# A change to a kernel

A Trainium2 kernel in Tile. Each change is traced through the code before it is run; then its result is given, and at the end why.

## The inputs

From the reference program:

~~~python
kernel_name = 'mk_gnn_preln_d1_gnn_r8_719f78'
~~~

The reference program's inputs, by name, type and shape:

~~~text
x: float32 [12500, 128]
src: int32 [212500]
dst: int32 [212500]
edge_attr_128: float32 [212500, 128]
edge_weight1: float32 [212500, 1]
L0_gnn_Wq: float32 [128, 128]
L0_gnn_bq: float32 [128]
L0_gnn_Wk: float32 [128, 128]
L0_gnn_bk: float32 [128]
L0_gnn_Wv: float32 [128, 128]
L0_gnn_bv: float32 [128]
L0_gnn_Wo: float32 [128, 128]
L0_gnn_bo: float32 [128]
L0_gnn_lam: float32 []
~~~

## The kernel

This version passes the check below. Parts that the changes do not touch are left out, as marked.

~~~python
from contextlib import ExitStack
import concourse.bass as bass
import concourse.tile as tile
from concourse import mybir
from concourse._compat import with_exitstack
F32 = mybir.dt.float32
BF = mybir.dt.bfloat16
I32 = mybir.dt.int32
AF = mybir.ActivationFunctionType
ALU = mybir.AluOpType
AX = mybir.AxisListType
PSUM = bass.MemoryType.PSUM
DRAM = bass.MemoryType.DRAM
HEADS = 8
# ... lines 15 to 20 left out
def general_path(ctx: ExitStack, tc: tile.TileContext, x, src, dst, edge_attr,
                              edge_weight, Wq, bq, Wk, bk, Wv, bv, Wo, bo, lam, out):
    nc = tc.nc
    N, F = x.shape
    E = src.shape[0]
    P = 128
    NH = -(-N // P)
    NREST = N - (NH - 1) * P
    NPART, NFIN = 14, 7
    assert F == P and NH % NPART == 0 and NH % NFIN == 0
    J = E // P
# ... lines 32 to 38 left out
    R = 32
    LOG, ATT, DST = 24, 24, 25
    consts = ctx.enter_context(tc.tile_pool(name="consts", bufs=1))
# ... lines 42 to 52 left out
    nc.vector.tensor_scalar(ident_hi, ident, float(P), None, op0=ALU.mult)
# ... lines 54 to 57 left out
    slots = consts.tile([P, P], BF, name="slots")
    nc.gpsimd.iota(slots, pattern=[[1, P]], base=0, channel_multiplier=0,
                   allow_small_or_imprecise_dtypes=True)
# ... lines 61 to 87 left out
    with tc.tile_pool(name="wload", bufs=2) as wload, \
            tc.tile_pool(name="wps", bufs=2, space=PSUM) as wps:
# ... lines 90 to 105 left out
    with tc.tile_pool(name="prep", bufs=1) as prep:
# ... lines 107 to 135 left out
    with tc.tile_pool(name="node", bufs=2) as node, \
            tc.tile_pool(name="node_ps", bufs=2, space=PSUM) as node_ps, \
            tc.tile_pool(name="hist", bufs=4) as hist, \
            tc.tile_pool(name="hist_ps", bufs=1, space=PSUM) as hist_ps:
        for lo in range(0, NH, NPART):
# ... lines 141 to 149 left out
            for i in range(NPART):
# ... lines 151 to 153 left out
                h_ps = node_ps.tile([P, P], F32, name="h_ps")
# ... lines 155 to 157 left out
                qv_ps = node_ps.tile([P, 2, F], F32, name="qv_ps")
# ... lines 159 to 176 left out
        before = hist.tile([P, 1], F32, name="before", bufs=1)
        nc.vector.tensor_copy(before, before_ps)
        nc.vector.tensor_scalar(end, upto, before, None, op0=ALU.add)
        nc.vector.tensor_sub(start, end, degree)
    def to_rows(pool, at, shape, name):
        p = shape[0]
        a = pool.tile([P] + shape[1:], I32, name=name + "_a")
        b = pool.tile([P] + shape[1:], I32, name=name + "_b")
        c = pool.tile([P] + shape[1:], I32, name=name + "_c")
        nc.vector.tensor_scalar(a[:p], at, P - 1, 4, op0=ALU.bitwise_and, op1=ALU.logical_shift_left)
        nc.vector.tensor_scalar(b[:p], at, 7, C - 1, op0=ALU.logical_shift_right, op1=ALU.bitwise_and)
        nc.vector.tensor_scalar(c[:p], at, 11, 11, op0=ALU.logical_shift_right,
                                op1=ALU.logical_shift_left)
        nc.vector.tensor_tensor(a[:p], a[:p], b[:p], op=ALU.bitwise_or)
        nc.vector.tensor_tensor(a[:p], a[:p], c[:p], op=ALU.bitwise_or)
        return a
    with tc.tile_pool(name="work", bufs=3) as work, \
            tc.tile_pool(name="tables", bufs=3) as tables, \
            tc.tile_pool(name="edge_ps", bufs=1, space=PSUM) as edge_ps:
        whole = edge_attr[:J * P, :].rearrange("(p j) f -> p j f", p=P)
        table = start
        for j, nb, p in groups:
            ea = work.tile([P, B, F], F32, name="ea", bufs=4)
            if j < J:
                nc.sync.dma_start(ea, whole[:, j:j + nb, :])
# ... lines 202 to 225 left out
            at = work.tile([P, 2, B], F32, name="at")
# ... lines 227 to 230 left out
                same = work.tile([P, P], F32, name="same", bufs=2)
# ... lines 232 to 242 left out
            row = to_rows(work, place[:p, :nb], [p, nb], "row")
# ... lines 244 to 256 left out
            line = work.tile([P, B, R], F32, name="line")
# ... lines 258 to 263 left out
            for b in range(nb):
                put = nc.gpsimd.indirect_dma_start(
                    out=ordered, out_offset=bass.IndirectOffsetOnAxis(ap=row[:p, b:b + 1], axis=0),
                    in_=line[:p, b, :], in_offset=None)
                tc.declare_no_dep(put.ins, group="puts", reason="each edge has a row of its own")
                tc.add_to_no_dep_group("puts", put.ins)
    edges.release()
    W = 512
# ... lines 272 to 274 left out
    with tc.tile_pool(name="scan", bufs=2) as scan, \
            tc.tile_pool(name="scan_ps", bufs=2, space=PSUM) as scan_ps, \
            tc.tile_pool(name="back_ps", bufs=2, space=PSUM) as back_ps:
        last_d, last_m, last_den, last_num = None, None, None, None
        for s in range(NS):
            ls = scan.tile([P, 4, C, R], F32, name="ls", bufs=3)
            nc.sync.dma_start(ls.rearrange("p g c r -> p g (c r)"), lists[s])
            for c0 in range(0, C, NB):
# ... lines 283 to 314 left out
                keep = scan.tile([P, W], F32, name="keep")
                nc.scalar.activation(keep, fall, AF.Exp, scale=SCALE)
# ... lines 317 to 323 left out
                nc.vector.tensor_tensor_scan(den, keep, e, 0.0 if last_den is None else last_den,
                                             op0=ALU.mult, op1=ALU.add)
                nc.vector.tensor_tensor_scan(num, keep, ew, 0.0 if last_num is None else last_num,
# ... lines 327 to 330 left out
                for i, t in enumerate((m[:, 1:], den, num)):
# ... lines 332 to 338 left out
    with tc.tile_pool(name="ends", bufs=1) as ends, \
            tc.tile_pool(name="fin", bufs=2) as fin, \
            tc.tile_pool(name="fin_ps", bufs=2, space=PSUM) as fin_ps:
        valid = ends.tile([P, 4, NH], F32, name="valid")
        pen = ends.tile([P, 4, NH], F32, name="pen")
        spot = ends.tile([P, 4, NH], I32, name="spot")
        some = ends.tile([P, NH], F32, name="some")
        nc.vector.tensor_scalar(some, degree, 0.0, None, op0=ALU.is_gt)
        for g in range(4):
            s_g = fin.tile([P, NH], F32, name="s_g")
            e_g = fin.tile([P, NH], F32, name="e_g")
# ... lines 350 to 355 left out
        rows = to_rows(ends, spot, [P, 4, NH], "rows")
        for lo in range(0, NH, NFIN):
            st = fin.tile([P, NFIN, 4, 3 * R], F32, name="st", bufs=3)
            for i in range(NFIN):
                for g in range(4):
                    nc.gpsimd.indirect_dma_start(
                        out=st[:, i, g, :], out_offset=None, in_=states,
                        in_offset=bass.IndirectOffsetOnAxis(ap=rows[:, g, lo + i:lo + i + 1], axis=0))
            part = slice(lo, lo + NFIN)
            top = fin.tile([P, NFIN, LOG], F32, name="top")
# ... lines 366 to 373 left out
            sums = fin.tile([P, 2, NFIN, LOG], F32, name="sums")
            for g in range(4):
                w_g = fin.tile([P, NFIN, LOG], F32, name="w_g")
                nc.vector.tensor_sub(w_g, st[:, :, g, 0:LOG], top)
                nc.scalar.activation(w_g, w_g, AF.Exp, scale=SCALE)
                for i in range(2):
# ... lines 380 to 382 left out
                    else:
                        t_g = fin.tile([P, NFIN, LOG], F32, name="t_g")
# ... lines 385 to 388 left out
            score = fin.tile([P, NFIN, HEADS], F32, name="score")
            nc.vector.tensor_add(score, sums[:, 1, :, 0:HEADS], sums[:, 1, :, HEADS:2 * HEADS])
            nc.vector.tensor_add(score, score, sums[:, 1, :, 2 * HEADS:])
            nc.vector.tensor_mul(score, score,
                                 some[:, part, None].to_broadcast([P, NFIN, HEADS]))
            h = fin.tile([P, NFIN, F], F32, name="h")
            nc.vector.tensor_mul(h.rearrange("p n (h d) -> p (n h) d", d=DIM),
                                 v_sb[:, part, :].rearrange("p n (h d) -> p (n h) d", d=DIM),
                                 score.rearrange("p n h -> p (n h)")[:, :, None]
                                 .to_broadcast([P, NFIN * HEADS, DIM]))
            y = fin.tile([P, NFIN, F], F32, name="y")
            for i in range(0, NFIN, B):
# ... lines 401 to 404 left out
                hT = fin.tile([P, B, P], F32, name="hT")
# ... lines 406 to 410 left out
                o = fin.tile([P, B, F], F32, name="o")
# ... lines 412 to 420 left out
def ordered_path(ctx: ExitStack, tc: tile.TileContext, flag, x, src, dst, edge_attr, edge_weight,
                 Wq, bq, Wk, bk, Wv, bv, Wo, bo, lam, out):
    nc = tc.nc
    N, F = x.shape
    E = src.shape[0]
    P = 128
    NI = -(-N // P)
    NP = P * NI
    BE, JN = 512, 4
# ... lines 430 to 432 left out
    G = T - 1
    RB = 4
    RW = NB // RB
    RC = RB * BE
    EL = E - (NB - 1) * BE
    assert S * G + 1 == NB and NB % RB == 0 and EL % JN == 0
    W = 38
    K3 = 3 * W
    H3 = 3 * HEADS
    R = S * H3
    HEAD = 64
    NU, CU = NI // 2, 7
    CH = 2 * CU
    UN = 2 * P
    LAST = N // 2 - (NU - 1) * P
    assert NI % 2 == 0 and NU % CU == 0 and N % 2 == 0 and 96 <= LAST < P
    START, RATE, NEAR = round(G * BE * N / E), BE * N // E, 90
    PACE, CLOSE = BE * N / E, 60
# ... lines 451 to 453 left out
    assert all(abs(c - PACE * (s * G + FROM) - P / 2) < P / 2 - CLOSE for s, c in enumerate(CUTS))
    def parts_of(u):
        of = [(s, max(UN * u, BOUNDS[s]), min(UN * (u + 1), BOUNDS[s + 1])) for s in range(S)]
        return [(s, lo, hi) for s, lo, hi in of if lo < hi]
    def stored_at(u):
        of = parts_of(u)
# ... lines 460 to 474 left out
    consts = ctx.enter_context(tc.tile_pool(name="consts", bufs=1))
# ... lines 476 to 488 left out
    before = consts.tile([P, 1], F32, name="before")
# ... lines 490 to 511 left out
    end_bases = consts.tile([1, SP1], I32, name="end_bases")
# ... lines 513 to 517 left out
    gath = edges.enter_context(tc.tile_pool(name="gath", bufs=QQ))
    load = edges.enter_context(tc.tile_pool(name="load", bufs=2))
    pinned = {}
    def pin(inst):
        engine = str(inst.ins.engine)
        if engine in pinned:
            tc.add_manual_dep(inst.ins, pinned[engine], mybir.DependencyInfo(
                mybir.DependencyClass.NoSync, mybir.DependencyReason.DATA), reason="in order")
        pinned[engine] = inst.ins.name
        return inst
# ... lines 528 to 536 left out
    def fetch(t):
# ... lines 538 to 541 left out
        of = bass.AP(far_d.tensor, far_d.offset + lo, [[G * BE, S], [0, H3], [1, BE + 1]])
        pin(nc.sync.dma_start(far, of))
        at = [mybir.EngineType.SP] + [mybir.EngineType.Activation] * (t >= G - 2)
        loads, base_v[t] = nc.values_load_multi_w_load_instructions(
            bases[0:1, t:t + (S - 1) * G + 1:G], engines=at, min_val=0, max_val=N - 1,
            skip_runtime_bounds_check_because="the indices of nodes are below N")
# ... lines 548 to 553 left out
        at, part = block_rows(t)
# ... lines 555 to 557 left out
    def fetch_rows(t, of=range(S)):
# ... lines 559 to 562 left out
        for s in of:
            win = pin(nc.sync.dma_start(st[t]["win"][:, s, :],
                                        q3_table[bass.ds(base_v[t][s] * 3, K3), :]))
            apart(win, [term_stores[u] for u in units_of(s, t)])
    def units_of(s, t):
        at = PACE * (s * G + t)
# ... lines 569 to 571 left out
    def apart(inst, keep=()):
        tc.declare_no_dep(inst.ins, group="terms", keep=keep,
                          reason="rows of other nodes, as checked")
        tc.add_to_no_dep_group("terms", inst.ins)
    def put_terms(u, q3):
        put = pin(nc.sync.dma_start(
            q3_table[3 * u * UN:3 * (u + 1) * UN, :].rearrange("(p k) f -> p (k f)", k=6),
            q3.rearrange("p k t f -> p (k t f)")))
        apart(put)
        term_stores[u] = put.ins
# ... lines 582 to 594 left out
    def gather(g, of=range(JN), close=False):
        if g < end:
# ... lines 597 to 600 left out
            for j in of:
                at = raw_i[:, t, s, j:j + 1] if g < RAW else src_i[:, s * G + t, j:j + 1]
                rows = pin(nc.gpsimd.indirect_dma_start(
                    out=qq[:, j, :], out_offset=None, in_=x if g < RAW else q_table,
                    in_offset=bass.IndirectOffsetOnAxis(ap=at, axis=0)))
                if close or g < RAW and g * JN + j >= AHEAD:
                    tc.add_manual_dep(rows.ins, pinned[sums_of], mybir.DependencyInfo(
                        mybir.DependencyClass.Sync, mybir.DependencyReason.SCHED_ONLY),
                        reason="one for each group of nodes")
                if (g - LOOK, j) in behind:
                    tc.add_manual_dep(rows.ins, behind[g - LOOK, j], mybir.DependencyInfo(
                        mybir.DependencyClass.Sync, mybir.DependencyReason.SCHED_ONLY),
                        reason="close behind the products")
    few, sums_of = {}, str(mybir.EngineType.DVE)
    def fetch_few():
        few["i"] = consts.tile([EL, 2], I32, name="few_i")
        for i, t in enumerate((src, dst)):
            pin(nc.sync.dma_start(few["i"][:, i:i + 1], t[end * BE:, None]))
    def gather_few():
        rows = gath.tile([P, JN, F], F32, name="qq")[:EL]
        few["q"], few["ea"] = rows[:, 0:2, :], rows[:, 2, :]
# ... lines 622 to 636 left out
    with tc.tile_pool(name="prep", bufs=1) as prep, \
            tc.tile_pool(name="node", bufs=2) as node, \
            tc.tile_pool(name="prep_ps", bufs=2, space=PSUM) as prep_ps, \
            tc.tile_pool(name="node_ps", bufs=3, space=PSUM) as node_ps:
# ... lines 641 to 654 left out
        pin(nc.gpsimd.iota(of_row, pattern=[[0, JN], [0, S], [1, W]], base=1, channel_multiplier=0,
                           allow_small_or_imprecise_dtypes=True))
# ... lines 657 to 674 left out
        rest = E - (RW - 1) * RC
        lam_sb = prep.tile([RW, 1], F32, name="lam_sb")
        b_row = prep.tile([1, 3, F], F32, name="b_row")
        def load_edges():
            pin(nc.vector.memset(src_r[96:, rest:], 0))
            pin(nc.vector.memset(weight[96:, rest:], 1.0))
            pin(nc.vector.memset(dst_r[96:, 1 + rest:], N))
# ... lines 682 to 684 left out
            for i, w in enumerate((Wv, Wk, Wo)):
# ... lines 686 to 690 left out
            for i, b in enumerate((bv, bk, bo)):
# ... lines 692 to 696 left out
        def turn_edges(of, to, which=range(RB)):
# ... lines 698 to 705 left out
            return prep.tile([P, RC], BF, name="of", bufs=2)[:RW]
# ... lines 707 to 712 left out
        def edges_3(a):
            if a == 0:
                for i, lo in enumerate((1, BE, HEAD, 0)):
# ... lines 716 to 747 left out
        def biases():
            terms = prep.tile([1, 3, 3, F], BF, name="terms")
            rest = prep.tile([1, 3, F], F32, name="rest")
            pin(nc.vector.tensor_copy(terms[:, 0], b_row))
            pin(nc.vector.tensor_sub(rest, b_row, terms[:, 0]))
            pin(nc.vector.tensor_copy(terms[:, 1], rest))
            pin(nc.vector.tensor_sub(terms[:, 2], rest, terms[:, 1]))
# ... lines 755 to 764 left out
        def count(i):
# ... lines 766 to 772 left out
            batches.pop(0)
# ... lines 774 to 776 left out
            total, apart, sq = sums3[:, 0], sums3[:, 1], sums3[:, 2]
            pin(nc.vector.tensor_add(total, stats[:, :, 1], stats[:, :, 4]))
            pin(nc.vector.tensor_sub(apart, stats[:, :, 1], stats[:, :, 4]))
            pin(nc.vector.tensor_add(sq, stats[:, :, 2], stats[:, :, 5]))
            pin(nc.vector.scalar_tensor_tensor(apart, apart, F / 4.0, apart, op0=ALU.mult,
                                               op1=ALU.mult))
            pin(nc.vector.tensor_add(sq, sq, apart))
            measured.append((lo, hi, total, sq))
        def ready():
            while measured:
                lo, hi, total, sq = measured.pop(0)
# ... lines 788 to 802 left out
        def turn_h(g):
            n = len(tiles_of(g))
            h_ps = node_ps.tile([P, JN, P], F32, name="h_ps")
            for b, i in enumerate(tiles_of(g)):
# ... lines 807 to 809 left out
        def nodes_q(g):
            n = len(tiles_of(g))
            q_ps = node_ps.tile([P, JN, F], F32, name="q_ps")
# ... lines 813 to 822 left out
        def terms_of(u, half):
# ... lines 824 to 828 left out
            else:
                q3 = q3s.pop(u)
# ... lines 831 to 851 left out
        for g in range(-2, GN + max(RAW, len(new) + 1)):
# ... lines 853 to 866 left out
            elif g >= 11 and pieces:
                f, a = pieces.pop(0)
# ... lines 869 to 893 left out
    fin = ctx.enter_context(tc.tile_pool(name="fin", bufs=2))
# ... lines 895 to 902 left out
    def halves_of(ab, engine):
        pin(engine.tensor_add(ab[:, :, 0, :], ab[:, :, 0, :], ab[:, :, 1, :]))
    def inverse_of(ab):
        den = ab[:, :, 0, 0:H3]
        pin(nc.vector.tensor_scalar(den, den, 1e-30, None, op0=ALU.max))
        pin(nc.vector.reciprocal(den, den))
    def heads_of(ab, score, engine):
        den, num = ab[:, :, 0, 0:H3], ab[:, :, 0, H3:]
        pin(engine.tensor_mul(num, num, den))
        pin(engine.tensor_add(score, num[:, :, 0:HEADS], num[:, :, HEADS:2 * HEADS]))
        pin(engine.tensor_add(score, score, num[:, :, 2 * HEADS:]))
    def scores_of(ab, score):
        halves_of(ab, nc.vector)
        inverse_of(ab)
        heads_of(ab, score, nc.vector)
    class Nodes:
        def __init__(self, of):
            self.of = of
            self.n = 2 * len(of)
            self.h = self.hT = None
        def load_x(self, to=None):
            self.x = fin.tile([P, JN, F], F32, name="x_in", bufs=3) if to is None else to
            for i, u in enumerate(self.of):
                unit_in(self.x[:, 2 * i:2 * i + 2, :], u)
        def load_sums(self, to=None):
            self.ab = fin.tile([P, JN, 2, 2 * H3], F32, name="ab", bufs=3) if to is None else to
            for i, u in enumerate(self.of):
                for s, lo, hi in parts_of(u):
                    at = slice((lo - u * UN) // 2, (hi - u * UN) // 2)
                    pin(nc.sync.dma_start(
                        self.ab[at, 2 * i:2 * i + 2].rearrange("p k i c -> p k (i c)"),
                        sums[s][lo:hi].rearrange("(p k) i c -> p k (i c)", k=2)))
        def normalize(self, lo, hi):
            if lo == 0 and self.h is None:
                self.h = fin.tile([P, JN, F], F32, name="h", bufs=3)
            for b in range(lo, min(hi, self.n)):
                n = 2 * self.of[b // 2] + b % 2
                pin(nc.scalar.activation(self.h[:, b, :], self.x[:, b, :], AF.Relu,
                                         bias=shift[:, n:n + 1], scale=inv[:, n:n + 1]))
        def scores(self):
            n = self.n
            score = self.score = fin.tile([P, JN, HEADS], F32, name="score")
            scores_of(self.ab[:, :n], score[:, :n])
        def turn(self, to):
            for b in range(self.n):
                pin(nc.tensor.transpose(to[:, b, :], self.h[:, b, :], ident))
            if self.hT is None:
                self.hT = fin.tile([P, JN, P], F32, name="hT")
            pin(nc.scalar.copy(self.hT[:, :self.n], to[:, :self.n]))
        def product(self, to, bias, w):
            pin(nc.tensor.matmul(to[:, :self.n, :], ones3, bias[:, :self.n, :], start=True, stop=False))
            for b in range(self.n):
                pin(nc.tensor.matmul(to[:, b, :], self.hT[:, b, :], w, start=False,
                                     stop=(b == self.n - 1)))
        def project_v(self, to):
            self.held = self.v = to
            self.product(to, bv3, wv)
        def weigh(self, to):
            pin(nc.vector.tensor_mul(
                self.h[:, :self.n, :].rearrange("p n (h d) -> p (n h) d", d=DIM),
                to[:, :self.n, :].rearrange("p n (h d) -> p (n h) d", d=DIM),
                self.score[:, :self.n, :].rearrange("p n h -> p (n h)")[:, :, None]
                .to_broadcast([P, self.n * HEADS, DIM])))
        def project_o(self, to):
            n = self.n
            self.product(to, bo3, wo)
# ... lines 969 to 982 stand in the diff
                if u < NU - 1:
                    pin(nc.sync.dma_start(units(out, u, 1, F)[:, 0, :], y))
                else:
                    pin(nc.sync.dma_start(out[u * UN:, :].rearrange("(p k) f -> p (k f)", k=2),
                                          y[:LAST, :]))
    class Ends(Nodes):
        def __init__(self):
            self.n = SP1
# ... lines 991 to 997 stand in the diff
        def rows(self, t, s):
            return t[bass.ds(self.base[s], P)]
        def load_x(self, to, stat):
            self.x, self.stat = to, stat
            for s in range(SP1):
                pin(nc.sync.dma_start(to[:, s, :], self.rows(x, s)))
                for i in range(2):
                    pin(nc.sync.dma_start(stat[:, s, i:i + 1], self.rows(stats_d[i][:, None], s)))
        def load_sums(self, to, beyond):
            for s in range(SP1):
                pin(nc.sync.dma_start(to[:, s].rearrange("p i c -> p (i c)"),
                                      self.rows(sums[s + beyond].rearrange("n i c -> n (i c)"), s)))
        def normalize(self, lo, hi):
            for s in range(lo, hi):
                pin(nc.scalar.activation(self.h[:, s, :], self.x[:, s, :], AF.Relu,
# ... lines 1013 to 1019 stand in the diff
            pairs[t] = Nodes([todo.pop(0)[1], todo.pop(0)[1]])
    rest = sorted([u for _, u in todo] + [u for u in range(NU) if stored_at(u) is None])
    rest, whole = [Nodes(rest[i:i + 2]) for i in range(0, len(rest) - 1, 2)], Nodes(rest[-1:])
    assert whole.of[0] == NU - 1 and PACE * (SP1 * G + FROM) - CLOSE > UN * (NU - 1)
    ends = Ends()
    with tc.tile_pool(name="work", bufs=2) as work, \
            tc.tile_pool(name="scan", bufs=2) as scan, \
            tc.tile_pool(name="ps", bufs=1, space=PSUM) as ps:
        kqs, eTs, qds, ohs, lTs, prods = {}, {}, {}, {}, {}, {}
        def bank(g, i):
            if g not in kqs:
                kqs[g] = ps.tile([P, 2, JN, F], F32, name="kq_ps", bufs=2)
            return kqs[g][:, i]
        def one_hots(g):
            if g < end:
                oh = ohs[g] = work.tile([K3, BE], BF, name="oh", bufs=5)
                d = places[g // S][:K3, g % S, :]
                pin(nc.scalar.activation(d, d, AF.Abs, bias=before[:K3]))
                pin(nc.scalar.activation(oh, d, AF.Relu, bias=1.0, scale=-1.0))
        def turn(g):
            eT_ps = ps.tile([P, JN, P], F32, name="eT_ps", bufs=1)
            for j in range(JN):
                pin(nc.tensor.transpose(eT_ps[:, j, :], eas[g // S][:, g % S, j * F:(j + 1) * F], ident))
            eT = work.tile([P, JN, P], F32, name="eT", bufs=2)
            pin(nc.scalar.copy(eT, eT_ps))
            eTs[g] = eT
        def project(g):
            k_ps = bank(g, 0)
            pin(nc.tensor.matmul(k_ps, ones3, bk3, start=True, stop=False))
            for j in range(JN):
                pin(nc.tensor.matmul(k_ps[:, j, :], eTs[g][:, j, :], wk, start=False,
                                     stop=(j == JN - 1)))
            del eTs[g]
        def spread_q(g):
            s, d = g % S, st[g // S]
            qd_ps = bank(g, 1)
            for j in range(JN):
                pin(nc.tensor.matmul(qd_ps[:, j, :], ohs[g][:, j * P:(j + 1) * P],
                                     d["win"][:, s, :], start=(j == 0), stop=(j == JN - 1)))
            qds[g] = work.tile([P, JN, F], F32, name="qd")
            pin(nc.scalar.copy(qds[g], qd_ps))
            del ohs[g]
        def logits(g):
            s, t = g % S, g // S
            if s == 0:
                lTs[t] = scan.tile([P, JN, S, H3], F32, name="lT", bufs=3)
            alone = t == G - 1 and s > 2
            lo = s if alone else max(0, s - 1 + s % 2)
# ... lines 1068 to 1081 left out
        ends_ab = scan.tile([P, len(rest) * JN + 2 + SP1, 2, 2 * H3], F32, name="ends_ab", bufs=1)
# ... lines 1083 to 1085 left out
        def small(shape, name):
            return ps.tile(shape, F32, name=name, tag="small", bufs=3)
        l_end = scan.tile([R, HEAD], F32, name="l_end", bufs=1)
        nc.vector.memset(l_end, 0.0)
        def turn_logits(t):
            l_ps = small([R, P, JN], "l_ps")
# ... lines 1092 to 1099 left out
        def logits_few():
            eT_ps = small([P, EL], "few_ps")
# ... lines 1102 to 1104 left out
            k_ps = small([EL, F], "few_ps")
# ... lines 1106 to 1114 left out
            l_ps = small([H3, EL], "few_ps")
# ... lines 1116 to 1130 left out
        def spread_far(t):
            far_ps = st[t]["far_ps"] = small([R, BE], "far_ps")
            pin(nc.scalar.copy(far_ps, st[t]["far"][:, 1:]))
        def scan_back(t):
            d = st[t]
            if t < G:
                m = d["m"] = scan.tile([R, BE], F32, name="m")
                far = d["far"][:, BE:0:-1] if "far_ps" not in d else d["far_ps"][:, ::-1]
                pin(nc.vector.tensor_tensor_scan(m[:, ::-1], far, d["u"][:, ::-1],
                                                 d["head"][:, 0:1], op0=ALU.add, op1=ALU.max))
            else:
                head = st[t - 1]["head"]
                m = d["m"] = scan.tile([R, HEAD], F32, name="m_end", bufs=1)
                pin(nc.vector.tensor_sub(m, head, l_end))
        held = {}
        def other_terms(t, s):
            if s == 0 and "u" in held:
                q3 = held["q3"]
                pin(nc.vector.tensor_sub(q3[:, :, 2, :], held["q"], q3[:, :, 1, :]))
                put_terms(held["u"], q3)
                held.clear()
            if s == 0 and other_units and due_at[other_units[0]] <= t + 6:
                u = held["u"] = other_units.pop(0)
                held["q"] = work.tile([P, 2, F], F32, name="more_q", bufs=2)
                pin(nc.sync.dma_start(held["q"].rearrange("p k f -> p (k f)"),
                                      units(q_table, u, 1, F)[:, 0, :]))
            if "u" not in held:
                return
            if s == 2:
                held["q3"] = work.tile([P, 2, 3, F], BF, name="more_q3", bufs=2)
                pin(nc.scalar.copy(held["q3"][:, :, 0, :], held["q"]))
            elif s == 3:
                pin(nc.vector.tensor_sub(held["q"], held["q"], held["q3"][:, :, 0, :]))
            elif s == 4:
                pin(nc.scalar.copy(held["q3"][:, :, 1, :], held["q"]))
        def examine():
            n = 5
            seen = scan.tile([RW, n, RB], F32, name="seen", bufs=1)
            base, top, first, prev = [marks[:, i] for i in range(4)]
            pin(nc.vector.tensor_sub(seen[:, 0], top, base))
            pin(nc.vector.tensor_scalar(seen[:, 0], seen[:, 0], float(W) - 0.5, None, op0=ALU.is_gt))
            pin(nc.vector.tensor_sub(seen[:, 1], first, prev))
# ... lines 1173 to 1179 left out
            some = scan.tile([RW, 1], F32, name="some", bufs=1)
            pin(nc.vector.tensor_reduce(some, seen.rearrange("r i a -> r (i a)"), AX.X, ALU.max))
            some_ps = small([1, RW], "some_ps")
# ... lines 1183 to 1197 left out
            for i, lo in enumerate((FROM, G)):
# ... lines 1199 to 1203 left out
            pin(nc.vector.tensor_scalar(far_end[:, 0], far_end[:, 0], float(N - P), None, op0=ALU.min))
            pin(nc.vector.tensor_copy(end_bases, far_end[:, 0]))
            pin(nc.vector.tensor_reduce(found[:, 4:5], found[:, 0:4], AX.X, ALU.max))
            pin(nc.vector.tensor_copy(flag, found[:, 4:5]))
        def turn_max(t):
            d = st[t]
            n, width = (P, BE) if t < G else (HEAD // JN, HEAD)
            both = small([P, JN * (R + S)], "m_ps")
            m_ps = d["mT"] = both[:, :JN * R].rearrange("p (j r) -> p j r", j=JN)
            at, part = block_rows(t)
            d["att"] = both[:, JN * R:].rearrange("p (j s) -> p j s", j=JN)
            for j in range(JN):
                pin(nc.tensor.transpose(m_ps[:n, j, :], d["m"][:, j:width:JN], ident[:R, :R]))
            pin(nc.scalar.copy(d["att"], att_t[:, part, :].rearrange("p (s b) j -> p j s b", b=G)
                               [:, :, :, at]))
# ... lines 1219 to 1234 left out
        def weigh_powers(t):
            att = st[t]["att"][:, :, :, None]
            back = st[t]["back"]
            n = P if t < G else HEAD // JN
            pin(nc.vector.tensor_mul(back[:n, :, :, 1, :], back[:n, :, :, 0, :],
                                     att[:n].to_broadcast([n, JN, S, H3])))
        def select(t):
            at, part = block_rows(t)
            ends = ends_t[t % 2 if t < G - 1 else t - G + 3]
            pin(nc.sync.dma_start(ends[1:, :], rel_d[part].rearrange("(s b) (j p) -> s b j p", b=G, j=JN)
                                  [:, at, :, :]))
        def show_ends(t):
            sel = st[t]["sel"] = work.tile([P, JN, S, W], F32,
                                            name="sel" if t < G - 1 else "sel_end", bufs=2)
            for i in range(0, JN, 2):
                d = small([P, 2, S, W], "d_ps")
# ... lines 1251 to 1256 left out
        def to_rows(t):
            d = st[t]
            n = P if t < G else HEAD // JN
            w_ps = small([TRIO * W, S, 2 * H3], "w_ps")
            for lo, own in trios:
                at = own[0]
                for j in range(JN):
                    pin(nc.tensor.matmul(w_ps[:, own[0]:own[-1] + 1, :].rearrange("p s c -> p (s c)"),
                                         d["sel"][:n, j, lo:lo + TRIO, :].rearrange("p s w -> p (s w)"),
                                         d["back"][:n, j, at:at + len(own)].rearrange(
                                             "p s i c -> p (s i c)"),
                                         start=(at == 0 and j == 0), stop=(at > 0 and j == JN - 1)))
            rows = work.tile([TRIO * W, S, 2 * H3], F32, name="rows")
            pin(nc.scalar.copy(rows, w_ps))
            d["rows"] = rows
        def put_rows(t, of=range(S)):
            for lo, own in trios:
                for s in own:
                    if s not in of:
                        continue
                    top = (s - lo) * W
                    first = 1 if t == 0 and s > 0 else 0
                    upto = 1 if t == T - 1 and s < S - 1 else W
                    pin((nc.scalar if t >= G - 2 and s % 2 else nc.sync).dma_start(
                        sums[s][first:NP][bass.ds(base_v[t][s], upto - first), t % 2, :],
                        st[t]["rows"][top + first:top + upto, s, :]))
            if S - 1 in of:
                del st[t], base_v[t]
        def later(f, t, *more):
            if 0 <= t < T:
                f(t, *more)
        def nodes_before(t, s):
            new, old = pairs.get(t - t % 2), pairs.get(t - t % 2 - 2)
            if old and t % 2 == 0 and s == 0:
                old.weigh(old.held)
            if old and t % 2 == 0 and s == 2:
                old.project_o(small([P, JN, F], "node_ps"))
        def nodes_between(t, s):
            new, old = pairs.get(t - t % 2), pairs.get(t - t % 2 - 2)
            even = t % 2 == 0
            if new and even and s == 0:
                new.load_x()
            if new and even and s == 2:
                new.normalize(0, 2)
            if new and even and s == 3:
                new.load_sums()
                new.normalize(2, 4)
            if new and not even and s == 3:
                new.scores()
            if new and not even and s == 1:
                new.turn(small([P, JN, P], "node_ps"))
            if new and not even and s == 4:
                new.project_v(small([P, JN, F], "node_ps"))
            if old and even and s == 0:
# ... lines 1311 to 1317 stand in the diff
        last_nodes = rest + [whole, ends]
        assert len(last_nodes) == len(starts)
        late, turned = {}, {2: (0, 1), 5: (2, 3), 7: (4,)}
        def halves(n=2):
            return [gath.tile([P, JN, F], F32, name="qq") for _ in range(n)]
        def begin_rest(at):
            if at == 0:
                ends.load_bases()
            if at in turned:
                late.update(zip(turned[at], halves(len(turned[at]))))
            for r, (of, begin) in enumerate(zip(last_nodes, starts)):
                if at == begin:
                    to, of.h = halves()
                    if of is ends:
                        spare = halves(1)[0].rearrange("p j f -> p (j f)")
                        ends.beyond = spare[:, :SP1 * 4 * H3].rearrange(
                            "p (s i c) -> p s i c", s=SP1, i=2)
                        of.load_x(to, spare[:, SP1 * 4 * H3:SP1 * (4 * H3 + 2)].rearrange(
                            "p (s i) -> p s i", i=2))
                    else:
                        of.load_x(to)
                if at == begin + 2:
                    of.normalize(0, 4)
                if at == begin + 3:
                    of.hT = late[r]
                    of.turn(small([P, JN, P], "node_ps"))
        banks = []
        def hold(of, apart=False):
            if apart:
                of.held = ps.tile([P, JN, F], F32, name="eT_ps", bufs=1)
            else:
                of.held = banks.pop(0)
            of.product(of.held, bv3, wv)
        def more_banks():
            both = ps.tile([P, 2, JN, F], F32, name="kq_ps", bufs=2)
            banks.extend([both[:, 0], both[:, 1]])
        products = str(mybir.EngineType.PE)
        leaving, last_pair = pairs[G - 3], pairs[G - 1]
        fetch_rows(0)
        fetch(1)
        fetch_places(1)
        fetch_rows(1)
        one_hots(0)
        turn(0)
        project(0)
        spread_q(0)
        turn(1)
        one_hots(1)
        one_hots(2)
        for g in range(end):
# ... lines 1368 to 1377 left out
            if g + 2 < end:
                turn(g + 2)
                behind[g + 1, 2] = pinned[products]
            if s == 4:
                later(weigh_powers, t - 2)
            logits(g)
            if s == 3:
                later(powers, t - 2)
            one_hots(g + 3)
            if s == 0:
                if t > 0:
                    turn_logits(t - 1)
                later(select, t - 2)
                later(spread_far, t - 2)
            elif s == 1:
                later(scan_on, t - 1)
                later(scan_back, t - 2)
                if t == 1:
                    logits_few()
            elif s == 2:
                if t == G - 2:
                    show_ends(G - 1)
                later(turn_max, t - 2)
                fetch_places(t + 2)
            elif s == 3:
                later(show_ends, t - 2)
                fetch(t + 2)
            elif t < G - 1:
                later(to_rows, t - 2)
            ahead, k = (t + 2, s - 3) if s > 2 else (t + 1, s + 2)
            if ahead > 1:
                fetch_rows(ahead, [k])
            if g < end - 1:
                later(put_rows, t - 2 if s == 4 else t - 3, [(s + 1) % S])
            if t == G - 3 and 0 < s < 3:
                select(G - 2 + s)
            if t == G - 2 and s == 4:
                show_ends(G)
            if t == G - 1 and s == 0:
                select(G - 2)
            if t == G - 1 and s == 4:
                show_ends(G - 2)
            behind[g + 1, 3] = pinned[products]
            nodes_between(t, s)
            other_terms(t, s)
            if g == 12 * S:
                examine()
            begin_rest(g - (end - BEGIN))
            if g == end - 2:
                hold(rest[0], True)
# ... lines 1428 to 1433 stand in the diff
                    stats_d[i][UN * u:UN * (u + 2)].rearrange("(u p k) -> p u k", p=P, k=2),
                    (shift if i else inv)[:, 2 * u:2 * u + 4].rearrange("p (u k) -> p u k", k=2)))
            if g < S:
                of = units_with(g)
                pin(nc.scalar.dma_start(
                    sums[g][of[0] * UN:(of[0] + len(of)) * UN].rearrange(
                        "(n p) i c -> p n (i c)", p=P),
                    blank[:, None, :].to_broadcast([P, 2 * len(of), 2 * 2 * H3])))
        tiles = [i * JN for i in range(len(rest) + 1)]
        first, after = tiles[-1], tiles[-1] + 2
        total = after + SP1
        score = scan.tile([P, total, HEADS], F32, name="end_score", bufs=1)
        def shares(r):
            part = slice(tiles[r], tiles[r + 1])
            return ends_ab[:, part], score[:, part]
        leaving.store()
        for r, of in enumerate(rest):
# ... lines 1451 to 1541 stand in the diff
    nc = tc.nc
    given = (x, src, dst, edge_attr, edge_weight, Wq, bq, Wk, bk, Wv, bv, Wo, bo, lam, out)
    flags = ctx.enter_context(tc.tile_pool(name="flags", bufs=1))
    flag = flags.tile([1, 1], I32, name="flag")
    ordered_path(tc, flag, *given)
    other = nc.values_load(flag[0:1, 0:1], min_val=0, max_val=1)
    with tc.If(other != 0):
        general_path(tc, *given)
_INS = ['x', 'src', 'dst', 'edge_attr_128', 'edge_weight1', 'L0_gnn_Wq', 'L0_gnn_bq', 'L0_gnn_Wk',
        'L0_gnn_bk', 'L0_gnn_Wv', 'L0_gnn_bv', 'L0_gnn_Wo', 'L0_gnn_bo', 'L0_gnn_lam']
_OUTS = [((12500, 128), 'float32')]
def kernel(**inputs):
    import numpy as _np
    import concourse.bacc as _bacc
    import concourse.tile as _tile
    from concourse import mybir as _mybir
    from concourse.bass_utils import run_bass_kernel_spmd as _run
    nc = _bacc.Bacc("TRN2", target_bir_lowering=False, num_devices=1)
    arrays, args = {}, []
    for name in _INS:
        a = _np.ascontiguousarray(inputs[name])
        arrays[f"in_{name}_dram"] = a
        args.append(nc.dram_tensor(f"in_{name}_dram", a.shape, _mybir.dt.from_np(a.dtype), kind="ExternalInput").ap())
    for i, (shape, dtype) in enumerate(_OUTS):
        dt = _mybir.dt.from_np(_np.dtype(dtype))
        args.append(nc.dram_tensor(f"out_{i}_dram", shape, dt, kind="ExternalOutput").ap())
    with _tile.TileContext(nc) as tc:
        kernel_body(tc, *args)
    r = _run(nc, [arrays], core_ids=[0])
    got = tuple(r.results[0][f"out_{i}_dram"] for i in range(len(_OUTS)))
    return got[0]
~~~

## The check

Each version is built for the chip and then run in the instruction-level simulator with its race detector on. The run must end, and the outputs must be finite and agree with the reference within bounds. A version can fail by a data race, a semaphore race, a deadlock, NaN or inf, wrong values, a read of memory that it has not written, or a refusal by the build. The simulator fills memory that was never written with NaN and refuses most reads of bytes that still belong to an earlier tile. Tile gives a tile its slot at its first write; tiles of one tag take their slots in the order in which the code first writes them, while other ready work may be reordered; a deadlock over slots is found when the kernel is built.

## Change 1, to the kernel above

~~~diff
--- before.py
+++ after.py
@@ -969,14 +969,12 @@
             o = self.h[:, :n]
             self.held = to
             pin(nc.scalar.activation(o, to[:, :n], AF.Copy, scale=SLOPE))
-        def take_larger(self, apart=False):
-            o, v = self.h[:, :self.n], self.held[:, :self.n]
-            pin(nc.vector.tensor_max(o if apart else v, o, v))
-            if apart:
-                self.held = self.h
-        def add_x(self, engine):
+        def take_larger(self):
+            v = self.held[:, :self.n]
+            pin(nc.vector.tensor_max(v, self.h[:, :self.n], v))
+        def add_x(self):
             v, y = self.held[:, :self.n], self.x[:, :self.n]
-            pin(engine.tensor_add(y, v, y))
+            pin(nc.vector.tensor_add(y, v, y))
         def store(self):
             for i, u in enumerate(self.of):
                 y = self.x[:, 2 * i:2 * i + 2, :].rearrange("p k f -> p (k f)")
@@ -991,7 +989,8 @@
             self.h = self.hT = None
         def load_bases(self):
             loads, self.base = nc.values_load_multi_w_load_instructions(
-                end_bases[0:1, :], engines=[mybir.EngineType.SP], min_val=0, max_val=N - P,
+                end_bases[0:1, :], engines=[mybir.EngineType.SP, mybir.EngineType.Activation],
+                min_val=0, max_val=N - P,
                 skip_runtime_bounds_check_because="the rows of an end lie below N")
             for load_of in loads:
                 pin(load_of)
@@ -1013,7 +1012,11 @@
                                          bias=self.stat[:, s, 1:2], scale=self.stat[:, s, 0:1]))
         def store(self):
             for s in range(SP1):
-                pin(nc.sync.dma_start(self.rows(out, s), self.x[:, s, :]))
+                put = pin((nc.scalar if s % 2 else nc.sync).dma_start(self.rows(out, s),
+                                                                      self.x[:, s, :]))
+                tc.declare_no_dep(put.ins, group="ends", keep=(),
+                                  reason="rows of other ends, as checked")
+                tc.add_to_no_dep_group("ends", put.ins)
     pairs, todo = {}, sorted((stored_at(u), u) for u in range(NU) if stored_at(u) is not None)
     for t in range(0, T - 1, 2):
         if len(todo) > 1 and todo[1][0] <= t:
@@ -1311,7 +1314,7 @@
                 old.turn(small([P, JN, P], "node_ps"))
             if old and even and s == 2:
                 old.take_larger()
-                old.add_x(nc.vector)
+                old.add_x()
             if old and not even and s == 0:
                 old.store()
         starts = (0, 1, 3, 4, 6)
@@ -1428,6 +1431,7 @@
             if g == end - 1:
                 last_pair.turn(small([P, JN, P], "node_ps"))
                 more_banks()
+                hold(rest[1])
             if S <= g < S + 2 * SP1:
                 u, i = STATS[(g - S) // 2], g % 2
                 pin(nc.sync.dma_start(
@@ -1451,91 +1455,74 @@
             of.load_sums(shares(r)[0])
         ends.load_sums(ends.beyond, 1)
         halves_of(last_pair.ab, nc.gpsimd)
-        for r in range(len(rest)):
-            halves_of(shares(r)[0], nc.gpsimd)
+        halves_of(ends_ab[:, :first], nc.gpsimd)
+        halves_of(ends.beyond, nc.gpsimd)
         turn_logits(G - 1)
         inverse_of(last_pair.ab)
+        last_pair.project_v(banks.pop(0))
         scan_on(G - 1)
-        to_rows(G - 3)
-        hold(rest[1])
-        put_rows(G - 3)
-        last_pair.score = fin.tile([P, JN, HEADS], F32, name="score")
-        heads_of(last_pair.ab, last_pair.score, nc.gpsimd)
-        halves_of(ends.beyond, nc.gpsimd)
         scan_back(G - 2)
         turn_max(G - 2)
-        last_pair.project_v(banks.pop(0))
         scan_on(G)
+        scan_back(G - 1)
+        to_rows(G - 3)
+        put_rows(G - 3)
+        turn_max(G - 1)
         powers(G - 2)
-        scan_back(G - 1)
-        turn_max(G - 1)
-        weigh_powers(G - 2)
         scan_back(G)
         turn_max(G)
         powers(G - 1)
+        weigh_powers(G - 2)
+        to_rows(G - 2)
         powers(G)
         weigh_powers(G - 1)
-        to_rows(G - 2)
-        inverse_of(shares(0)[0])
-        heads_of(*shares(0), nc.gpsimd)
+        to_rows(G - 1)
         weigh_powers(G)
-        put_rows(G - 2)
-        for t in (G - 1, G):
-            to_rows(t)
+        to_rows(G)
+        for t in (G - 2, G - 1, G):
             put_rows(t)
+        ends.load_sums(ends_ab[:, after:], 0)
         whole.load_sums(ends_ab[:, first:after])
-        ends.load_sums(ends_ab[:, after:], 0)
-        for r in range(1, len(rest)):
-            inverse_of(shares(r)[0])
-            heads_of(*shares(r), nc.gpsimd)
+        last_pair.score = fin.tile([P, JN, HEADS], F32, name="score")
+        heads_of(last_pair.ab, last_pair.score, nc.vector)
+        last_pair.weigh(last_pair.held)
+        last_pair.turn(small([P, JN, P], "node_ps"))
         more_banks()
-        last_pair.weigh(last_pair.held)
-        for r in range(2):
-            rest[r].score = shares(r)[1]
-            rest[r].weigh(rest[r].held)
-        last_pair.turn(small([P, JN, P], "node_ps"))
-        rest[0].turn(small([P, JN, P], "node_ps"))
         hold(rest[2])
         last_pair.project_o(small([P, JN, F], "node_ps"))
-        rest[2].score = shares(2)[1]
-        rest[2].weigh(rest[2].held)
-        rest[1].turn(small([P, JN, P], "node_ps"))
-        last_pair.take_larger(True)
-        last_pair.add_x(nc.gpsimd)
-        last_pair.store()
-        rest[0].project_o(small([P, JN, F], "node_ps"))
+        inverse_of(ends_ab[:, :first])
+        heads_of(ends_ab[:, :first], score[:, :first], nc.vector)
+        for r, of in enumerate(rest):
+            of.score = shares(r)[1]
+            of.weigh(of.held)
+            of.turn(small([P, JN, P], "node_ps"))
+            if r == 0:
+                last_pair.take_larger()
+                last_pair.add_x()
+                last_pair.store()
+        for r, of in enumerate(rest):
+            of.project_o(small([P, JN, F], "node_ps"))
+            of.take_larger()
+            of.add_x()
+            of.store()
         hold(whole)
-        rest[2].turn(small([P, JN, P], "node_ps"))
-        rest[0].take_larger(True)
-        rest[0].add_x(nc.gpsimd)
-        rest[0].store()
-        rest[1].project_o(small([P, JN, F], "node_ps"))
         hold(ends, True)
-        rest[1].take_larger(True)
-        rest[1].add_x(nc.gpsimd)
-        rest[1].store()
-        rest[2].project_o(small([P, JN, F], "node_ps"))
         halves_of(ends_ab[:, first:], nc.vector)
         pin(nc.vector.tensor_add(ends_ab[:, after:, 0, :], ends_ab[:, after:, 0, :],
                                  ends.beyond[:, :, 0, :]))
         inverse_of(ends_ab[:, first:])
         heads_of(ends_ab[:, first:], score[:, first:], nc.vector)
         whole.score, ends.score = score[:, first:after], score[:, after:]
-        ends.weigh(ends.held)
-        ends.turn(small([P, JN, P], "node_ps"))
-        whole.weigh(whole.held)
-        whole.turn(small([P, JN, P], "node_ps"))
-        rest[2].take_larger()
-        rest[2].add_x(nc.vector)
-        rest[2].store()
-        ends.project_o(small([P, JN, F], "node_ps"))
-        whole.project_o(small([P, JN, F], "node_ps"))
-        ends.take_larger()
-        ends.add_x(nc.vector)
-        ends.store()
-        whole.take_larger()
-        whole.add_x(nc.vector)
-        whole.store()
+        both = (ends, whole)
+        for of in both:
+            of.weigh(of.held)
+            of.turn(small([P, JN, P], "node_ps"))
+        for of in both:
+            of.project_o(small([P, JN, F], "node_ps"))
+        for of in both:
+            of.take_larger()
+            of.add_x()
+            of.store()
 @with_exitstack
 def kernel_body(ctx: ExitStack, tc: tile.TileContext, x, src, dst, edge_attr,
                               edge_weight, Wq, bq, Wk, bk, Wv, bv, Wo, bo, lam, out):
~~~

### Trace

1. Hunks in order.
- `take_larger` loses `apart`; it always writes `held` in PSUM. `add_x` always runs on `nc.vector`.
- `load_bases` loads the `end_bases` registers on SP and on Activation.
- `Ends.store` alternates sync and scalar queues, and its DMAs join a no-dependency group "ends".
- `old.add_x()` loses its argument.
- `hold(rest[1])` moves into the loop at `g == end - 1`, after `more_banks()` (tag `kq_ps`).
- Tail: the gpsimd half sums are merged; `last_pair.project_v` moves earlier; the order of `scan_back`, `turn_max`, `powers`, `weigh_powers`, `to_rows`, `put_rows` changes (tags `small`, `rows`); the node work is rearranged into loops (tags `small`, `kq_ps`, `eT_ps`).

2. `take_larger`: `tensor_max(v, h, v)`. v is a PSUM fp32 tile, h is in SBUF. One PSUM tensor input and a 4-byte PSUM write are both legal on VectorE by the Trainium skill's page on PSUM. Input and output are the same elements in place. `add_x` reads PSUM v and SBUF x and writes SBUF x, also legal. Removing GpSimd from these two removes no wait, since Tile derives them from the accesses.

3. `load_bases`: the Activation engine now needs the register, because `self.rows(out, s)` is used by `nc.scalar` for odd s. The list of engines covers both. `load_x` and `load_sums` still use sync, which stays in the list.

4. `Ends.store` with `keep=()`: could two ends overlap in `out`? Each end covers P rows from `self.base[s]`, near separate boundaries. Could an end and an ordinary unit overlap? The unit stores are not in group "ends", so the declared exemption concerns only ends against ends. The distance between ends is about N / S rows against 128, because the boundaries follow segments of G blocks at PACE. The exact bases come from data, and `examine` checks them in partly unseen lines. No overlap follows from the printed lines.

5. PSUM banks for held products. `kq_ps` is [P, 2, 4, 128] fp32, 4096 B, two banks, with bufs=2, so 4 banks. `eT_ps` is 1 bank and `small` is 3 banks, 8 in all. At `g == end - 1` `more_banks()` provides two banks; its first write is now `hold(rest[1])`. Its slot was that of `kqs[end-2]`, whose `logits` is already issued before it. Is `rest[1].hT` ready? `starts[1]` is 1 and `turn` comes at 4, while `ends` must turn at 9, so the turn of rest[1] is several steps earlier. `last_pair.project_v(banks.pop(0))` takes the second half, in another bank. The list is then empty. The second `more_banks()` serves `hold(rest[2])` and `hold(whole)`. Its slot was that of `kqs[end-1]`, consumed by `logits(end-1)`. Pops and supplies match, 4 against 4.

6. `hold(ends, True)` reuses `eT_ps`, bufs=1. The earlier holder is rest[0], whose v is last read by `of.weigh(of.held)` in the first loop over `rest`, before the hold. Closed.

7. `small`, bufs=3. `turn_max(t)` takes a slot that lives until `weigh_powers(t)`, since `att` sits in it. New order: turn_max(G-2) one live, `to_rows(G-3)` takes and frees one, turn_max(G-1) two live, turn_max(G) three live, then `powers(G-1)`, then `weigh_powers(G-2)` frees the first, then `to_rows(G-2)` takes it. Three slots suffice if `powers` takes none; its body is left out. After `weigh_powers(G-1)` the next `w_ps` has room as well.

8. `rows`: `rows = work.tile([TRIO * W, S, 2 * H3], F32, name="rows")`. No bufs argument, and the pool is `tc.tile_pool(name="work", bufs=2)`, so there are two slots. The readers are only the DMAs of `put_rows`. By hand, with slots A and B:
- `to_rows(G-3)` writes A; `put_rows(G-3)` follows at once and reads A.
- `to_rows(G-2)` writes B.
- `to_rows(G-1)` writes A again after the puts of G-3, which come earlier in the code. Possible.
- `to_rows(G)` needs B. B is released only after every DMA of `put_rows(G-2)`, which the code now places after `to_rows(G)`, in `for t in (G - 2, G - 1, G): put_rows(t)`.
Before the change each `to_rows` of G-2, G-1 and G was followed by its own `put_rows`, so at most two tiles were live.

9. Can the scheduler rescue this by issuing the puts of G-2 first? Sync queue: the even segments use `nc.sync`, and no `rows` copy is pinned there, so these could run early. Odd segments: `nc.scalar if t >= G - 2 and s % 2 else nc.sync`. For t = G-2, s = 1 and 3 are on the scalar queue, through `pin(...)`. `pin` adds a dependency on the previous pinned instruction of the same engine. The writer of the third tile is `pin(nc.scalar.copy(rows, w_ps))` of `to_rows(G)`, also on Activation and earlier in the code. So the scalar DMAs of `put_rows(G-2)` must follow the copy of G, while that copy waits for the slot those DMAs release. This is a cycle on every schedule, and no other release of B exists: `d["rows"]` is read nowhere else in the printed lines.

10. Could an earlier tile leave B free in another way? Counting from any slot, G-2, G-1 and G are three tiles with all their readers after the third write, against two slots. The parity does not matter.

11. Remaining tail. `halves_of(ends_ab[:, :first])` covers the shares loaded before it. `heads_of(..., nc.vector)` follows `inverse_of`. `last_pair.project_o` holds one `small` until its `add_x` in the r == 0 pass, while `rest[0].turn` needs one more. The loop over `rest` frees each before the next. The last pair of `project_o` holds two. No further cycle appears.

12. Weighing: the only firm fault is step 8 with step 9, a slot cycle on tag `rows` between the Activation copy of `to_rows(G)` and the pinned scalar DMAs of `put_rows(G-2)`. It would be met when the kernel is built, before any run. The possible `powers` slot need in step 7 would give the same class. The forecast is a deadlock found at build.

Verdict before the run: it deadlocks (chance of passing: 3 in 100).

### Result

The version deadlocked.

~~~text
DeadlockException: Deadlock detected!
Tile rows_24809 (needed by I-24810, InstTensorCopy from kernel.py::1273) is waiting for a slot of tag 'rows' (without tag= or offset=, a tile's tag is its name) of pool 'work' (bufs=2); all of that tag's slots are held by rows_24784, rows_24797.
If the tiles on a line above must be live at the same time, raise bufs= for their tag or give some of them another tag.
  line 1555, in kernel: with _tile.TileContext(nc) as tc:
~~~

## Trying a fix

Steps 8 and 9 found this: rows_24809 is the tile of `to_rows(G)`, and rows_24784 and rows_24797, those of G-2 and G-1, hold both slots. `put_rows(G - 2)` must precede `to_rows(G)`; moving it alone suffices and leaves the SBUF total unchanged.

~~~diff
--- before.py
+++ after.py
@@ -1479,6 +1479,7 @@
         to_rows(G - 1)
         weigh_powers(G)
+        put_rows(G - 2)
         to_rows(G)
-        for t in (G - 2, G - 1, G):
+        for t in (G - 1, G):
             put_rows(t)
         ends.load_sums(ends_ab[:, after:], 0)
~~~

The scalar DMAs of G-2 now precede the Activation copy of G, so their release of the first slot no longer depends on that copy. The puts keep their order, and `st[G - 2]` has no printed reader after them. No space is added. The risk left is a second fault hidden behind the first: the left-out body of `powers`, the `small` slots of the rearranged tail, or the exemption in `Ends.store`. None shows in the printed lines. Chance of passing: 85 in 100.

The patched version passed the check.

The run confirms that moving `put_rows(G - 2)` alone is enough: the patched version builds and passes, though it was not run on a chip. The patch cures the fault and gives up only the grouping of the three `put_rows` calls behind `to_rows(G)`. A third slot for `rows` would be another place to mend, at the price of SBUF; that was not tried.

## Why change 1 failed

The deciding rule has two parts. Tile frees a slot only after the last use of its tile, and `pin` keeps the instructions of one engine in code order. A DMA that frees a slot must therefore not be pinned behind the write that waits for that slot. The first part shows in the message, the second in the body of `pin`. Before the change, each `put_rows` stood before the next `to_rows`, which kept these lines safe.

On a chip. The build stops while the instructions are being ordered, so no program exists and nothing reaches a chip.

The trace in hindsight. The forecast was right. Steps 8 to 10 decided it, and they hold.

Step 2 is false in "Removing GpSimd from these two". `take_larger` ran on `nc.vector` before the change too; only `add_x` was given `nc.gpsimd` in some calls. This has no bearing on the deadlock.

Step 7 rested on the left-out body of `powers`. The message names `rows`, not `small`, and the patched version builds with no cycle over `small`.

To carry over. When a reordering moves the stores of several tiles of one tag behind their producers, count the live tiles against `bufs`, and check whether any releasing DMA is pinned on the same engine behind the write that needs the slot.
